# A change to a kernel

A Trainium2 kernel in raw Bass. Each change is traced through the code before it is run; then its result is given, and at the end why.

## The inputs

From the reference program:

~~~python
kernel_name = 'mk_adaln_d1_jaxref_r4_297c4b'
~~~

The reference program's inputs, by name, type and shape:

~~~text
L0_attn_hidden_states: float32 [2, 2048, 256]
L0_attn_ln_gamma: float32 [256]
L0_attn_ln_beta: float32 [256]
L0_attn_W_qkv: float32 [768, 256]
L0_attn_b_qkv: float32 [768]
L0_attn_W_out: float32 [256, 256]
L0_attn_b_out: float32 [256]
L0_ffn_gate_w: float32 [8, 256]
L0_ffn_gate_b: float32 [8]
L0_ffn_w1: float32 [8, 256, 256]
L0_ffn_b1: float32 [8, 256]
L0_ffn_w2: float32 [8, 256, 256]
L0_ffn_b2: float32 [8, 256]
L0_ffn_w3: float32 [8, 256, 256]
L0_ffn_b3: float32 [8, 256]
L0_c: float32 [2, 256]
L0_wmod: float32 [256, 1536]
~~~

## The kernel

This version passes the check below. Parts that the changes do not touch are left out, as marked.

~~~python
import concourse.bass as bass
from concourse import mybir
from contextlib import ExitStack
P = 128
B, S, H = 2, 2048, 256
HEADS, HD = 16, 16
EXPERTS = 8
EPS = 1e-5
FLOOR = 0.25
KC = H // P
CHUNK = 512
CHUNKS = S // CHUNK
TILES = CHUNK // P
STILES = S // P
HEADROWS = B * HEADS
PARTS = 3
TERMS = 6
TROWS = TERMS * HD
HEAD_DMAS = 2 * TERMS
VW = 32
C_COND, C_BQK, C_LNG, C_LNB = 0, 4, 8, 10
C_EB = 12
C_IOTA = 44
NCOLS = 52
R_BV, R_BO, R_GB = 0, H, 2 * H
NROWS = 2 * H + EXPERTS
SA, CA, GA, SB_, CB, GB = range(6)
M_CA, M_SA, M_GA, M_GB = range(4)
def build(nc, x, cols, rows, wmod, wqkv_t, wout_t, gate_t, w1, w2, w3, b3, ident, ident_b, out):
    f32, f32r, bf16, u32 = mybir.dt.float32, mybir.dt.float32r, mybir.dt.bfloat16, mybir.dt.uint32
    ALU, ACT, AX = mybir.AluOpType, mybir.ActivationFunctionType, mybir.AxisListType
    ds = bass.ds
    ctx = ExitStack()
    def sb(name, shape, dt=f32):
        return ctx.enter_context(nc.sbuf_tensor(name, shape, dt))
    def sem(name):
        return ctx.enter_context(nc.semaphore(name))
    with ctx:
        q_parts = nc.dram_tensor("q_parts", [PARTS, HEADROWS * HD, S], bf16, kind="Internal").ap()
        k_parts = nc.dram_tensor("k_parts", [PARTS, HEADROWS * HD, S], bf16, kind="Internal").ap()
# ... lines 41 to 58 left out
        at = [0]
        def piece(n):
            at[0] += n
            return small[:, at[0] - n:at[0]]
        stats2 = piece(B * TILES * 6).rearrange("p (t n) -> p t n", n=6)
        mv2 = piece(B * TILES * 2).rearrange("p (t n) -> p t n", n=2)
# ... lines 65 to 74 left out
        free_at_first = piece(3)
        ctx_sum = [piece(TILES * (HD + 1)).rearrange("p (t n) -> p t n", t=TILES) for _ in range(2)]
        rec = [piece(4) for _ in range(B)]
        logits = sb("logits", [P, STILES, B, EXPERTS])
        mparts = [sb(f"mparts{n}", [P, PARTS, TILES], bf16) for n in range(2)]
        mrows = [sb(f"mrows{n}", [PARTS * TILES, P], bf16) for n in range(2)]
        b3g = sb("b3g", [P, B, H])
        early = ExitStack()
        def sb_early(name, shape, dt=f32):
            return early.enter_context(nc.sbuf_tensor(name, shape, dt))
        vall = sb_early("vall", [P, HEADROWS * STILES * HD])
        pall = sb_early("pall", [P, STILES * CHUNK])
        q6 = sb_early("q6", [P, 2, S], bf16)
        k6 = sb_early("k6", [P, 2, S], bf16)
        vs = sb_early("vs", [P, 2, STILES, VW])
        acc_sb = sb_early("acc_sb", [P, 2, CHUNK])
        xr = sb_early("xr", [P, B, H])
# ... lines 92 to 94 left out
        def sb_late(name, shape, dt=f32):
            return late.enter_context(nc.sbuf_tensor(name, shape, dt))
# ... lines 97 to 100 left out
        with nc.sbuf_tensor("call", [P, HEADROWS * STILES * HD], f32) as call:
# ... lines 102 to 104 left out
        late.close()
        v_heads = vall[:, :].rearrange("p (g t d) -> p g t d", t=STILES, d=HD)
        ctx_q = call[:, :].rearrange("p (n d) -> p n d", d=HD)
        ctx_h = call[:, :].rearrange("p (b h t d) -> p b h t d", b=B, h=HEADS, d=HD)
        s1 = call[:, :].rearrange("p (u b n) -> p u b n", u=4, b=B)
        h_tile = s1[:, 0].rearrange("p b (t f) -> p b t f", f=H)
# ... lines 111 to 118 left out
        t3v = t3[:, :].rearrange("p (u n) -> p u n", u=4)
        k6f = k6[:, :, :].bitcast(f32)
        wqkv = t3[:, 2 * TILES * H:2 * TILES * H + KC * 3 * H].rearrange("p (k n) -> p k n", k=KC)
        c_tile = [k6f[:, b].rearrange("p (t f) -> p t f", f=H) for b in range(B)]
        z_tile = [t3v[:, b].rearrange("p (t f) -> p t f", f=H) for b in range(B)]
        hc_t = ctx_t = [t3v[:, 2 + b].rearrange("p (k s) -> p k s", k=KC) for b in range(B)]
        cwt = [t3v[:, 2 + n, 0:CHUNK] for n in range(2)]
        h_full = t3v[:, 0].rearrange("p (n s) -> p n s", n=2)
        cond_b = t3v[:, 0, 0:KC * B * P].rearrange("p (k b n) -> p k b n", k=KC, b=B)
        gtmp = t3v[:, 1].rearrange("p (a n) -> p a n", a=2)
        GATES = STILES * B * EXPERTS
        gate_wide = [call[:, n * GATES:(n + 1) * GATES].rearrange("p (t e) -> p t e", e=EXPERTS) for n in range(4)]
        gate_slim = [call[:, 4 * GATES + n * STILES * B:4 * GATES + (n + 1) * STILES * B] for n in range(4)]
        gate_p = logits[:, :, :, :].rearrange("p t b e -> p (t b) e")
        gate_w = cw[:, :, :, :].rearrange("p t b e -> p (t b) e")
        GATE_PARTS = [slice(0, (CHUNKS - 1) * TILES * B), slice((CHUNKS - 1) * TILES * B, STILES * B)]
        w3g = gah[:, 0, :, :]
        ps = ctx.enter_context(nc.psum_tensor("ps", [P, 8, CHUNK], f32))
        TB = (0, 6)
        MISC, ACC = 7, 6
        RING = [0, 1, 2, 0, 1, 2, 0, 1, 0, 2, 1, 0, 2, 1, 0, 2]
        BACK = [next(d for d in range(1, 17) if RING[u - d] == RING[u]) for u in range(16)]
        SCORE, ST = 0, 3
        acc_ps = ps[:, ACC, :]
        ctx_ps = ps[:, MISC, :].rearrange("p (t g n) -> p t g n", t=TILES, g=4)
        mt_ps = ps[0:PARTS * TILES, MISC, 0:P // 2].bitcast(bf16)
        cols_in = sem("cols_in")
        const_in = sem("const_in")
        x_in = [sem(f"x_in{n}") for n in range(2)]
        wmod_in = [sem(f"wmod_in{n}") for n in range(2)]
        sig_done = sem("sig_done")
        cond_done = sem("cond_done")
        ca_mm = sem("ca_mm")
        mod_mm = sem("mod_mm")
        gates_done = sem("gates_done")
        fixed_done = sem("fixed_done")
        dve_step = sem("dve_step")
        pool_step = sem("pool_step")
        var_ready = sem("var_ready")
        std_ready = sem("std_ready")
        ln1_done = sem("ln1_done")
        h_ready = sem("h_ready")
        h_first = sem("h_first")
        xr_step = sem("xr_step")
        xr_done = sem("xr_done")
        rest_ready = sem("rest_ready")
        rest_own = sem("rest_own")
        ca_ready = sem("ca_ready")
        ga_copied = sem("ga_copied")
        nmr_ready = sem("nmr_ready")
        y_ready = sem("y_ready")
        xt_mm = sem("xt_mm")
        xn_ready = sem("xn_ready")
        qk_mm = sem("qk_mm")
        v_mm = sem("v_mm")
        part1_ready = sem("part1_ready")
        parts_ready = sem("parts_ready")
        v_ready = sem("v_ready")
        parts_out = [sem(f"parts_out{b}") for b in range(B)]
        head_in = [sem(f"head_in{s}") for s in range(2)]
        v_staged = sem("v_staged")
        scores_mm = sem("scores_mm")
        max_done = sem("max_done")
        top_done = sem("top_done")
        m_parts = sem("m_parts")
        mt_mm = sem("mt_mm")
        mt_copied = sem("mt_copied")
# ... lines 186 to 193 left out
        ctx_done = sem("ctx_done")
        c_copied = sem("c_copied")
        ct_mm = sem("ct_mm")
        ct_ready = sem("ct_ready")
        proj_mm = sem("proj_mm")
        proj_read = sem("proj_read")
        z_ready = sem("z_ready")
        ht_mm = sem("ht_mm")
        ht_ready = sem("ht_ready")
        gate_mm = sem("gate_mm")
        gl_read = sem("gl_read")
        logits_less = sem("logits_less")
        gate_exp = sem("gate_exp")
# ... lines 207 to 224 left out
        CONSTS = 7 * 16
        STEPS = HEADROWS * CHUNKS
        QUADS = STILES // 4
        OPS = 4 * TILES
        FLAT = EXPERTS * CHUNKS
        def wait_apart(eng, semaphore, value):
            eng.wait_ge(semaphore, value)
            eng.nop(nofuse=True)
        def on_two(ap, n):
            return ap.unsqueeze(1).to_broadcast([P, n, ap.shape[1]])
        block = ctx.enter_context(nc.Block())
        @block.sync
        def _(sp):
# ... lines 238 to 255 left out
            def store_parts(c, b):
                sp.wait_ge(parts_ready, c * (4 * B) + 4 * (b + 1))
                for o in range(4):
                    row = (b * KC + o % KC) * P
                    dst = (q_parts, k_parts)[o // KC][:, row:row + P, ds(c * CHUNK, CHUNK)]
                    sp.dma_start(dst.rearrange("r p s -> p r s"), parts[:, b, o]).then_inc(parts_out[b], 16)
# ... lines 262 to 264 left out
            def load_head(g, s):
                for term, (qr, kr) in enumerate(((0, 0), (0, 1), (0, 2), (1, 0), (1, 1), (2, 0))):
                    for dst, src, r in ((q6, q_parts, qr), (k6, k_parts, kr)):
                        sp.dma_start(dst[term * HD:(term + 1) * HD, s, :],
                                     src[r, ds(g * HD, HD), :]).then_inc(head_in[s], 16)
            def load_m(n, par, s, c):
                sp.wait_ge(mt_copied, n + 1)
                for r in range(PARTS):
                    sp.dma_start(q6[TROWS + r:TROWS + r + 1, s, c * CHUNK:(c + 1) * CHUNK],
                                 mrows[par][r * TILES:(r + 1) * TILES, :]).then_inc(m_in[par], 16)
# ... lines 275 to 280 left out
            def steps(i, first, last):
                for s in range(2):
                    if not (last and s == 1):
                        if not (first and s == 0):
                            sp.wait_ge(st_mm, (i * 2 + s) * (CHUNKS * STILES))
                        load_head(i * 2 + (s + 1), 1 - s)
                    for c in range(CHUNKS):
                        if last and s == 1 and c == CHUNKS - 1:
                            continue
                        n = i * (2 * CHUNKS) + (s * CHUNKS + c)
                        load_m(n + 1, (c + 1) % 2, (s + (c + 1) // CHUNKS) % 2, (c + 1) % CHUNKS)
# ... lines 292 to 295 left out
            def load_weights(e):
                for l, w in enumerate((w1, w2, w3)):
                    sp.dma_start(raw[:, l], w[e].rearrange("(k p) n -> p k n", p=P)).then_inc(raw_in, 16)
# ... lines 299 to 311 left out
        def _(pe):
# ... lines 313 to 364 left out
            def scores(n, s, c, u):
                t, kb = u // 4, u % 4
                if not (isinstance(n, int) and n == 0 and u < 3):
                    pe.wait_ge(max_done, n * OPS + (u - BACK[u] + 1))
                q0 = c * CHUNK + t * P
                mm(ps[:, SCORE + RING[u], :], q6[0:TROWS, s, q0:q0 + P],
                   k6[0:TROWS, s, kb * CHUNK:(kb + 1) * CHUNK], start=True, stop=True).then_inc(scores_mm, 1)
            def m_transpose(n, par):
                pe.wait_ge(m_parts, n + 1)
                nc.tensor.transpose(mt_ps, mparts[par][:, :, :].rearrange("p r t -> p (r t)"),
                                    idb[:, :]).then_inc(mt_mm, 1)
            def pv(n, s, q):
                pe.wait_ge(exp_done, n * STILES + 4 * (q + 1))
                if q == 0 and not (isinstance(n, int) and n == 0):
                    pe.wait_ge(acc_out, n)
                for j in range(4):
                    k = 4 * q + j
                    last = mm(ps[32 * j:32 * (j + 1), ACC, :], vs[:, s, k, :], prob[:, k, :],
                              start=(q == 0), stop=(q == QUADS - 1))
                last.then_inc(pv_mm, 1)
            def ctx_out(n, par):
                pe.wait_ge(acc_out, n + 1)
                for t in range(TILES):
                    last = nc.tensor.transpose(ps[:, MISC, t * P:(t + 1) * P], acc_sb[:, par, t * P:(t + 1) * P],
                                               idf[:, :])
                last.then_inc(ctx_mm, 1)
            def steps(i, first, last):
                for s in range(2):
                    for c in range(CHUNKS):
# ... lines 394 to 402 left out
                        for q in range(QUADS):
                            for j in range(4):
                                k = 4 * q + j
                                if not (step0 and k < 3):
                                    pe.wait_ge(exp_done, n * STILES + (k - BACK[k] + 1))
                                mm(ps[:, ST + RING[k], :], k6[0:TROWS + PARTS, s, k * P:(k + 1) * P],
                                   q6[0:TROWS + PARTS, s, c * CHUNK:(c + 1) * CHUNK],
                                   start=True, stop=True).then_inc(st_mm, 1)
# ... lines 411 to 421 left out
                            if q == QUADS - 1 and not step0:
# ... lines 423 to 426 left out
                                ctx_out(n - 1, (c + 1) % 2)
            pe.wait_ge(fixed_done, 1)
            pe.wait_ge(head_in[0], HEAD_DMAS * 16)
            pe.wait_ge(part1_ready, 4 * B * CHUNKS)
# ... lines 431 to 444 left out
            def front(c, first):
                for b in range(B):
                    pe.wait_ge(c_copied, c * B + (b + 1))
                    if b == 0 and not (isinstance(c, int) and c < 2):
                        pe.wait_ge(gl_read, (c - 1) * B)
                    for k in range(KC):
                        for t in range(TILES):
# ... lines 452 to 464 left out
            def back(c):
                for b in range(B):
                    pe.wait_ge(z_ready, c * B + (b + 1))
                    for k in range(KC):
                        for t in range(TILES):
                            last = nc.tensor.transpose(ps[:, TB[b] + k, t * P:(t + 1) * P],
                                                       z_tile[b][:, t, k * P:(k + 1) * P], idf[:, :])
                    last.then_inc(ht_mm, 1)
                for b in range(B):
                    pe.wait_ge(ht_ready, c * (2 * B) + 2 * (b + 1))
# ... lines 475 to 488 left out
            def cw_transpose(m):
                c, b = m // B, m % B
                pe.wait_ge(cw_done, 1 if c < CHUNKS - 1 else 2)
                if m >= 2:
                    pe.wait_ge(cwt_ready, m - 1)
                for t in range(TILES):
                    last = nc.tensor.transpose(ps[0:EXPERTS, 6 + m % 2, t * P:(t + 1) * P],
                                               cw[:, c * TILES + t, b, :], idf[:, :])
                last.then_inc(cwt_mm, 1)
            cw_transpose(0)
            for m in range(B * CHUNKS):
# ... lines 500 to 504 left out
                for t in range(TILES):
                    last = mm(ps[:, 2 + 2 * (m % 2) + t // 2, (t % 2) * H:(t % 2 + 1) * H],
                              cwt[m % 2][:, t * P:(t + 1) * P], b3g[:, m % B, :], start=True, stop=True)
                last.then_inc(b3_mm, 1)
            def three(o, stationary, moving):
                n = 0
                for k in range(KC):
                    for a, m in ((0, 0), (1, 0), (0, 1)):
                        last = mm(o, stationary[a](k), moving[m](k), start=(n == 0), stop=(n == 3 * KC - 1))
                        n += 1
                return last
            pe.wait_ge(ht_low, B * KC * CHUNKS)
            with pe.Fori(0, EXPERTS // 2) as e2:
                for s in range(2):
                    wait_apart(pe, w_split, e2 * 2 + (s + 1))
                    with pe.Fori(0, CHUNKS) as c:
                        f = e2 * (2 * CHUNKS) + c + s * CHUNKS
                        for b in range(B):
                            for fo in range(KC):
                                pe.wait_ge(relu_out, f * 8 + (2 * b + fo + 1))
                                three(ps[:, 2 * b + fo, :],
                                      [lambda k, w=w: w[:, s, 0, k, fo * P:(fo + 1) * P] for w in (wx_h, wx_l)],
                                      [lambda k, h=h: h[:, k, b, ds(c * CHUNK, CHUNK)] for h in (ht_h, ht_l)]
                                      ).then_inc(h_mm, 1)
                        for b in range(B):
                            pe.wait_ge(low_out, f * 8 + (2 * b + 4))
                            for fo in range(KC):
                                three(ps[:, 2 * b + fo, :],
                                      [lambda k, w=w: w[:, s, 1, k, fo * P:(fo + 1) * P] for w in (wx_h, wx_l)],
                                      [lambda k, h=h: h[:, 0, b, k, :] for h in (hid_h, hid_l)]).then_inc(h_mm, 1)
                        for b in range(B):
                            pe.wait_ge(low_out, f * 8 + (4 + 2 * b + 4))
                            for u in range(2):
                                pe.wait_ge(l3_out, f * 4 + (2 * b + u + 1))
                                for t in (2 * u, 2 * u + 1):
                                    last = three(ps[:, 4 + 2 * b + u, (t % 2) * H:(t % 2 + 1) * H],
                                                 [lambda k, h=h: h[:, 1, b, k, t * P:(t + 1) * P]
                                                  for h in (hid_h, hid_l)],
                                                 [lambda k, w=w: w[:, s, 2 + b, k, :] for w in (wx_h, wx_l)])
                                last.then_inc(l3_mm, 1)
        @block.scalar
        def _(act):
            act.wait_ge(cols_in, 16)
            nc.scalar.activation(sig, cs[:, C_COND:C_COND + 4], ACT.Exp, scale=-1.0).then_inc(sig_done, 1)
            def leave_psum():
                act.wait_ge(mod_mm, 1)
                for b in range(B):
                    for m, i in ((M_GA, GA), (M_GB, GB)):
                        nc.scalar.activation(mod[:, b, m], ps[:, 3 * b + i // 2, (i % 2) * H:(i % 2 + 1) * H], ACT.Copy)
                cview = ps[:, 6, 0:2 * KC * B].rearrange("p (m k b) -> p m k b", m=2, k=KC)
                nc.scalar.activation(modc[:, :, :, :], cview, ACT.Copy).then_inc(ga_copied, 1)
            def root(nth):
                act.wait_ge(var_ready, nth + 1)
                nc.scalar.activation(std2, var2, ACT.Sqrt).then_inc(std_ready, 1)
            def first_centred(c):
                act.wait_ge(nmr_ready, c + 1)
                for b in range(B):
                    for t in range(TILES):
                        n = b * TILES + t
                        x_t = xs[:, b, ds(c * TILES + t, 1), :].rearrange("p t f -> p (t f)")
                        last = nc.scalar.activation(h_tile[:, b, t, :], x_t, ACT.Identity,
                                                    scale=rstd2[:, n:n + 1], bias=nmr2[:, n:n + 1])
                    last.then_inc(ln1_done, 1)
            def transposed(c, b):
                act.wait_ge(xt_mm, c * B + (b + 1))
                for k in range(KC):
                    nc.scalar.activation(xn_t[:, b, k, :], ps[:, k, :], ACT.Identity,
                                         scale=cs[:, C_LNG + k:C_LNG + k + 1],
                                         bias=cs[:, C_LNB + k:C_LNB + k + 1]).then_inc(xn_ready, 1)
            def projected(c, b, o, first):
                act.wait_ge(qk_mm, c * (4 * B) + (4 * b + o + 1))
                if b == 1:
                    act.wait_ge(rest_own, c * 4 + (o + 1))
                elif not first:
                    act.wait_ge(rest_ready, c * 4 + (o - 3))
                bias = cs[:, C_BQK + o:C_BQK + o + 1]
                nc.scalar.activation(qk_f[:, o, :], ps[:, 2 + o, :], ACT.Identity, bias=bias)
                nc.scalar.activation(parts[:, b, o, 0, :], ps[:, 2 + o, :], ACT.Identity,
                                     bias=bias).then_inc(part1_ready, 1)
# ... lines 584 to 604 left out
            def acc_copy(n, par):
                act.wait_ge(pv_mm, (n + 1) * QUADS)
                nc.scalar.activation(acc_sb[:, par, :], acc_ps, ACT.Copy).then_inc(acc_out, 1)
            def m_copy(n, par, fresh, in_place):
                if not fresh:
                    act.wait_ge(m_in[par], in_place)
                act.wait_ge(mt_mm, n + 1)
                nc.scalar.activation(mrows[par][:, :], mt_ps, ACT.Copy).then_inc(mt_copied, 1)
            def steps(i, first, last):
                for s in range(2):
                    for c in range(CHUNKS):
                        n = i * (2 * CHUNKS) + (s * CHUNKS + c)
                        step0 = first and s == 0 and c == 0
                        for k in range(STILES):
# ... lines 619 to 621 left out
                            nc.scalar.activation(prob[:, k, :], ps[:, ST + RING[k], :], ACT.Exp,
                                                 scale=HD ** -0.5).then_inc(exp_done, 1)
                            if k == 4 and not step0:
                                if not (first and s == 0 and c < 3):
# ... lines 626 to 641 left out
            def front(c):
                for b in range(B):
                    if not (isinstance(c, int) and c == 0):
                        wait_apart(act, ct_mm, (c - 1) * B + (b + 1))
                    nc.scalar.activation(c_tile[b].rearrange("p t (h d) -> p h t d", d=HD),
                                         ctx_h[:, b, :, ds(c * TILES, TILES), :], ACT.Copy).then_inc(c_copied, 1)
                for b in range(B):
                    act.wait_ge(ct_mm, c * B + (b + 1))
# ... lines 650 to 654 left out
            def gate_exponent(part):
                act.wait_ge(logits_less, part + 1)
                n = GATE_PARTS[part]
                nc.scalar.activation(gate_p[:, n], gate_p[:, n], ACT.Exp).then_inc(gate_exp, 1)
            def back(c, last=False):
# ... lines 660 to 663 left out
                for b in range(B):
                    wait_apart(act, ht_mm, c * B + (b + 1))
                    for k in range(KC):
                        nc.scalar.activation(hc_t[b][:, k, :], ps[:, TB[b] + k, :], ACT.Identity,
# ... lines 668 to 686 left out
                    act.wait_ge(b3_mm, m - 1)
                nc.scalar.activation(cwt[m % 2][0:EXPERTS], ps[0:EXPERTS, 6 + m % 2, :], ACT.Copy).then_inc(cwt_ready, 1)
            act.wait_ge(acc_init, B * CHUNKS)
            with act.Fori(0, EXPERTS // 2) as e2:
                for s in range(2):
                    with act.Fori(0, CHUNKS) as c:
                        f = e2 * (2 * CHUNKS) + c + s * CHUNKS
                        for j in range(8):
                            l, b, fo = j // 4, j // 2 % 2, j % 2
                            bank, bias = ps[:, 2 * b + fo, :], exb[:, s, KC * l + fo:KC * l + fo + 1]
                            act.wait_ge(h_mm, f * 8 + (j + 1))
                            nc.scalar.activation(hid_h[:, l, b, fo, :], bank, ACT.Relu, bias=bias)
                            act.wait_ge(low_out, f * 8 + (j + 1))
                            nc.scalar.activation(h_full[:, j % 2, :], bank, ACT.Relu,
                                                 bias=bias).then_inc(relu_out, 1)
        @block.vector
        def _(dve):
            v = nc.vector
            count = [0]
            def step(ins):
                ins.then_inc(dve_step, 1)
                count[0] += 1
                dve.wait_ge(dve_step, count[0])
            dve.wait_ge(cols_in, 16)
            dve.wait_ge(sig_done, 1)
            step(v.tensor_scalar(mneg, sig, 1.0, None, ALU.add))
            step(v.reciprocal(mres, mneg))
            step(v.tensor_tensor(silu, mres, cs[:, C_COND:C_COND + 4], ALU.mult))
            for k in range(KC):
                v.tensor_copy(cond_b[:, k], silu[:, k * B:(k + 1) * B].unsqueeze(2).to_broadcast([P, B, P])
                              ).then_inc(cond_done, 1)
            step(v.memset(vs[:, :, :, HD:VW], 0.0))
            step(v.memset(b3g[:, :, :], 0.0))
            v.memset(k6[96:128, :, :], 1.0)
            v.memset(vs[:, :, :, HD:HD + 1], 1.0).then_inc(fixed_done, 1)
            LN = 7
            def normalise(src, b, at, nth):
                if b is None:
                    st, ag, rt, vr, sd = stats2, mv2, rstd2, var2, std2
                else:
                    st, ag, rt, vr, sd = stats[b], mv[b], rstd[b], var[b], std[b]
                tiles = B * TILES if b is None else TILES
                for t in range(tiles):
                    last = v.bn_stats(st[:, t, :], src(t))
                last.then_inc(dve_step, 1)
                wait_apart(dve, dve_step, at + 1)
                for t in range(tiles):
                    last = v.bn_aggr(ag[:, t, :], st[:, t, :])
                last.then_inc(dve_step, 1)
                dve.wait_ge(dve_step, at + 2)
                v.tensor_scalar(vr, ag[:, :, 1], EPS, None, ALU.add).then_inc(var_ready, 1)
                dve.wait_ge(std_ready, nth + 1)
                v.reciprocal(rt, sd).then_inc(dve_step, 1)
                dve.wait_ge(dve_step, at + 3)
                v.tensor_tensor(sd, rt, rt, ALU.mult).then_inc(dve_step, 1)
                dve.wait_ge(dve_step, at + 4)
                v.tensor_tensor(sd, sd, vr, ALU.mult).then_inc(dve_step, 1)
                dve.wait_ge(dve_step, at + 5)
                v.tensor_scalar(sd, sd, -0.5, 1.5, ALU.mult, ALU.add).then_inc(dve_step, 1)
                dve.wait_ge(dve_step, at + 6)
                v.tensor_tensor(rt, rt, sd, ALU.mult).then_inc(dve_step, 1)
                dve.wait_ge(dve_step, at + 7)
            def normalise_pair(src, at, nth):
                normalise(lambda t: src(t // TILES, t % TILES), None, at, nth)
            def centred(dst, src, b, t):
                return v.tensor_scalar(dst, src, mv[b][:, t, 0:1], rstd[b][:, t:t + 1], ALU.subtract, ALU.mult)
            def x_tile(b, t):
                return xs[:, b, ds(t, 1), :].rearrange("p t f -> p (t f)")
            LN1 = LN + 1
            def first_norm(c, at):
                normalise_pair(lambda b, t: x_tile(b, c * TILES + t), at, c * 2)
                v.scalar_tensor_tensor(nmr2, mv2[:, :, 0], -1.0, rstd2, ALU.mult, ALU.mult).then_inc(nmr_ready, 1)
                v.tensor_copy(mean1[:, :, ds(c * TILES, TILES)], mv2[:, :, 0].rearrange("p (b t) -> p b t", b=B))
                v.tensor_copy(rstd1[:, :, ds(c * TILES, TILES)], rstd2.rearrange("p (b t) -> p b t", b=B))
            def second_norm(c, at):
                def h_of(b, t):
                    if t == 0:
                        if not (isinstance(c, int) and c == 0):
                            wait_apart(dve, h_ready, c * B + (b + 1 - B))
                    return h_tile[:, b, t, :]
                normalise_pair(h_of, at, c * 2 + 1)
                for b in range(B):
                    for t in range(TILES):
                        last = centred(y_tile[:, b, t, :], h_tile[:, b, t, :], b, t)
                    last.then_inc(y_ready, 1)
            def split(c, b, at, first=False):
                for o in range(4):
                    if b == 0:
                        left = rest_v
                        if not (first and o == 0):
                            wait_apart(dve, parts_ready, c * (4 * B) + o)
                        dve.wait_ge(part1_ready, c * (4 * B) + (o + 1))
                        v.tensor_tensor(left, qk_f[:, o, :], parts[:, b, o, 0, :], ALU.subtract).then_inc(rest_own, 1)
                        dve.wait_ge(rest_own, c * 4 + (o + 1))
                    else:
                        left = rest[o]
                        dve.wait_ge(rest_ready, c * 4 + (o + 1))
                    v.tensor_copy(parts[:, b, o, 1, :], left).then_inc(dve_step, 1)
                    dve.wait_ge(dve_step, at + o + 1)
                    v.tensor_tensor(parts[:, b, o, 2, :], left, parts[:, b, o, 1, :],
                                    ALU.subtract).then_inc(parts_ready, 1)
                for u in range(2):
                    dve.wait_ge(v_mm, c * (2 * B) + (2 * b + u + 1))
                    v.tensor_tensor(
                        v_heads[:, b * HEADS:(b + 1) * HEADS, ds(c * TILES + 2 * u, 2), :].rearrange(
                            "p h t d -> p t h d"),
                        ps[:, 6 + u, :].rearrange("p (t h d) -> p t h d", t=2, d=HD),
                        on_two(rs[:, R_BV:R_BV + H], 2).rearrange("p t (h d) -> p t h d", d=HD),
                        ALU.add).then_inc(v_ready, 1)
            NORMS, SPLITS = 2 * LN, B * 4
            def pair(c, at, first):
                first_norm(c + 1, at)
                at += LN
                if not first:
                    split(c - 1, 1, at)
                    at += 4
                split(c, 0, at, first)
                second_norm(c + 1, at + 4)
            dve.wait_ge(x_in[0], 16 * B)
            base = count[0]
            first_norm(0, base)
            count[0] = base + LN
            dve.wait_ge(ca_mm, 1)
            for b in range(B):
                def blk(i):
                    return ps[:, 3 * b + i // 2, (i % 2) * H:(i % 2 + 1) * H]
                v.tensor_scalar(mod[:, b, M_CA], blk(CA), 1.0, None, ALU.add)
                last = v.tensor_copy(mod[:, b, M_SA], blk(SA))
            last.then_inc(ca_ready, 1)
            dve.wait_ge(ca_ready, 1)
            for b in range(B):
                dve.wait_ge(ln1_done, b + 1)
                h = h_tile[:, b]
                step(v.tensor_tensor(h, h, on_two(mod[:, b, M_CA], TILES), ALU.mult))
                v.tensor_tensor(h, h, on_two(mod[:, b, M_SA], TILES), ALU.add).then_inc(h_first, 1)
            dve.wait_ge(h_first, B)
            dve.wait_ge(x_in[1], 16 * B * (CHUNKS - 1))
            base = count[0]
            second_norm(0, base)
            base += LN
            dve.wait_ge(const_in, CONSTS)
            pair(0, base, True)
            base += NORMS + 4
            with dve.Fori(1, CHUNKS - 1) as c:
                pair(c, c * (NORMS + SPLITS) + (base - (NORMS + SPLITS)), False)
            base += (NORMS + SPLITS) * (CHUNKS - 2)
            split(CHUNKS - 2, 1, base)
            split(CHUNKS - 1, 0, base + 4)
            base += SPLITS
            dve.wait_ge(ga_copied, 1)
            count[0] = base
            v.tensor_scalar(modc[:, 1], modc[:, 1], 1.0, None, ALU.add)
            for b in range(B):
                g2 = mod[:, b, M_GA:M_GB + 1].rearrange("p m f -> p (m f)")
                v.tensor_scalar(gtmp[:, 0], g2, 0.0, 2.0, ALU.is_ge, ALU.mult)
                step(v.tensor_scalar(gtmp[:, 1], g2, -1.0, FLOOR, ALU.mult, ALU.max))
                step(v.tensor_tensor(gtmp[:, 1], g2, gtmp[:, 1], ALU.max))
                step(v.scalar_tensor_tensor(g2, gtmp[:, 0], -1.0, gtmp[:, 1], ALU.add, ALU.mult))
                v.tensor_tensor(gah[:, b, 0], mod[:, b, M_GA], mod[:, b, M_CA], ALU.mult)
                step(v.tensor_tensor(gtmp[:, 0, 0:H], mod[:, b, M_SA], rs[:, R_BO:R_BO + H], ALU.add))
                step(v.tensor_tensor(gah[:, b, 1], gtmp[:, 0, 0:H], mod[:, b, M_GA], ALU.mult))
                v.tensor_tensor(b3g[0:EXPERTS, b], b3s[:, :], mod[0:EXPERTS, b, M_GB], ALU.mult).then_inc(gates_done, 1)
            base = count[0]
            split(CHUNKS - 1, 1, base)
            base += 4
            def maximum(n, par, o):
                dve.wait_ge(scores_mm, n * OPS + (o + 1))
                if o == 0 and not (isinstance(n, int) and n < 2):
                    dve.wait_ge(top_done, n - 1)
                v.tensor_reduce(mx[par][:, o // 4, o % 4:o % 4 + 1], ps[:, SCORE + RING[o], :],
                                AX.X, ALU.max).then_inc(max_done, 1)
            def top(n, par, fresh):
                dve.wait_ge(max_done, (n + 1) * OPS)
                if not fresh:
                    dve.wait_ge(m_parts, n - 1)
                v.tensor_reduce(mtop[par], mx[par], AX.X, ALU.max).then_inc(top_done, 1)
            def context_sum(n, par):
                dve.wait_ge(ctx_mm, n + 1)
                if not (isinstance(n, int) and n < 2):
                    dve.wait_ge(ctx_done, n - 1)
                v.tensor_reduce(ctx_sum[par], ctx_ps[:, :, :, 0:HD + 1].rearrange("p t g n -> p t n g"),
                                AX.X, ALU.add).then_inc(ctx_read, 1)
            def context_rec(n, par):
                dve.wait_ge(ctx_read, n + 1)
                v.reciprocal(rec[par], ctx_sum[par][:, :, HD]).then_inc(rec_ready, 1)
            def steps(i, first, last):
                for s in range(2):
                    for c in range(CHUNKS):
                        n = i * (2 * CHUNKS) + (s * CHUNKS + c)
                        for o in range(OPS):
                            if not (last and s == 1 and c >= 2):
                                maximum(n + 2, c % 2, o)
                            if o == 1 and not (last and s == 1 and c == CHUNKS - 1):
                                top(n + 1, (c + 1) % 2, first and s == 0 and c == 0)
                            if not (first and s == 0 and c < 2):
                                if o == 3:
                                    context_sum(n - 2, c % 2)
                                elif o == 5:
                                    context_rec(n - 2, c % 2)
            for n in range(2):
                for o in range(OPS):
                    maximum(n, n, o)
                if n == 0:
                    top(0, 0, True)
            steps(0, True, False)
            with dve.Fori(1, HEADROWS // 2 - 1) as i:
                steps(i, False, False)
            steps(HEADROWS // 2 - 1, False, True)
            for n in (STEPS - 2, STEPS - 1):
                context_sum(n, n % 2)
                context_rec(n, n % 2)
            def proj_add(c, at):
                for b in range(B):
                    dve.wait_ge(proj_mm, c * B + (b + 1))
                    for u in range(2):
                        xt = xs[:, b, ds(c * TILES + 2 * u, 2), :]
                        last = v.tensor_tensor(xt, xt, ps[:, 2 + 2 * b + u, :].rearrange("p (t f) -> p t f", f=H),
                                               ALU.add)
                    last.then_inc(proj_read, 1)
                wait_apart(dve, proj_read, c * B + B)
                normalise_pair(lambda b, t: x_tile(b, c * TILES + t), at, c + 2 * CHUNKS)
                for b in range(B):
                    for t in range(TILES):
                        last = centred(z_tile[b][:, t, :], x_tile(b, c * TILES + t), b, t)
                    last.then_inc(z_ready, 1)
            def gate_logits(c):
                for b in range(B):
                    dve.wait_ge(gate_mm, c * B + (b + 1))
                    v.tensor_tensor(logits[:, ds(c * TILES, TILES), b, :],
                                    ps[:, b, 0:TILES * EXPERTS].rearrange("p (t e) -> p t e", e=EXPERTS),
                                    on_two(rs[:, R_GB:R_GB + EXPERTS], TILES), ALU.add).then_inc(gl_read, 1)
            dve.wait_ge(xr_done, HEADROWS // 2)
            left, where, one, two = gate_wide
            highest, at_highest, total, inv = gate_slim
            def over(a):
                return a.unsqueeze(2).to_broadcast([P, a.shape[1], EXPERTS])
            def gate_less(part):
                n = GATE_PARTS[part]
                step(v.tensor_reduce(highest[:, n], gate_p[:, n], AX.X, ALU.max))
                v.tensor_tensor(gate_p[:, n], gate_p[:, n], over(highest[:, n]), ALU.subtract).then_inc(logits_less, 1)
            def gate_choose(part):
                n = GATE_PARTS[part]
                g_, l_, w_, o_, t_ = (a[:, n] for a in (gate_p, left, where, one, two))
                iota = on_two(cs[:, C_IOTA:C_IOTA + EXPERTS], n.stop - n.start)
                dve.wait_ge(gate_exp, part + 1)
                step(v.tensor_reduce(total[:, n], g_, AX.X, ALU.add))
                step(v.reciprocal(inv[:, n], total[:, n]))
                step(v.tensor_tensor(l_, g_, over(inv[:, n]), ALU.mult))
                step(v.tensor_copy(g_, l_))
                for chosen in (o_, t_):
                    step(v.tensor_reduce(highest[:, n], l_, AX.X, ALU.max))
                    step(v.tensor_tensor(w_, l_, over(highest[:, n]), ALU.is_lt))
                    step(v.scalar_tensor_tensor(w_, w_, float(EXPERTS), iota, ALU.mult, ALU.add))
                    step(v.tensor_reduce(at_highest[:, n], w_, AX.X, ALU.min))
                    step(v.tensor_tensor(chosen, iota, over(at_highest[:, n]), ALU.is_equal))
                    if chosen is o_:
                        step(v.scalar_tensor_tensor(l_, o_, -2.0, l_, ALU.mult, ALU.add))
                wide = [P, n.stop - n.start, EXPERTS]
                v.tensor_tensor(o_, o_, g_[:, :, 0:1].to_broadcast(wide), ALU.mult)
                step(v.tensor_tensor(t_, t_, g_[:, :, 1:2].to_broadcast(wide), ALU.mult))
                v.tensor_tensor(gate_w[:, n], o_, t_, ALU.add).then_inc(cw_done, 1)
            proj_add(0, base)
            with dve.Fori(1, CHUNKS - 1) as c:
                gate_logits(c - 1)
                wait_apart(dve, ht_mm, c * B)
                proj_add(c, c * LN + base)
            gate_logits(CHUNKS - 2)
            dve.wait_ge(gl_read, B * (CHUNKS - 1))
            dve.wait_ge(c_copied, B * CHUNKS)
            count[0] = base + LN * (CHUNKS - 1)
            gate_less(0)
            dve.wait_ge(ht_mm, (CHUNKS - 1) * B)
            proj_add(CHUNKS - 1, count[0])
            count[0] += LN
            gate_choose(0)
            gate_logits(CHUNKS - 1)
            dve.wait_ge(gl_read, B * CHUNKS)
            gate_less(1)
            gate_choose(1)
            for m in range(B * CHUNKS):
                c, b = m // B, m % B
                dve.wait_ge(b3_mm, m + 1)
                for u in range(2):
                    xt = xs[:, b, c * TILES + 2 * u:c * TILES + 2 * u + 2, :]
                    last = v.tensor_tensor(xt, xt, ps[:, 2 + 2 * (m % 2) + u, :].rearrange(
                        "p (t f) -> p t f", f=H), ALU.add)
                last.then_inc(acc_init, 1)
            dve.wait_ge(acc_init, B * CHUNKS)
            v.memset(free_at_first[:, 0:1], 0.0).then_inc(relu_out, 4)
            v.memset(free_at_first[:, 1:2], 0.0).then_inc(l3_out, 4)
            v.memset(free_at_first[:, 2:3], 0.0).then_inc(low_out, 2)
            with dve.Fori(0, EXPERTS // 2) as e2:
                for s in range(2):
                    with dve.Fori(0, CHUNKS) as c:
                        f = e2 * (2 * CHUNKS) + c + s * CHUNKS
                        for j in range(8):
                            l, b, fo = j // 4, j // 2 % 2, j % 2
                            dve.wait_ge(relu_out, f * 8 + (4 + j + 1))
                            v.tensor_tensor(hid_l[:, l, b, fo, :], h_full[:, j % 2, :],
                                            hid_h[:, l, b, fo, :].bitcast(f32), ALU.subtract).then_inc(low_out, 1)
                        for b in range(B):
                            for u in range(2):
                                dve.wait_ge(l3_mm, f * 4 + (2 * b + u + 1))
                                for t in (2 * u, 2 * u + 1):
                                    tile = xs[:, b, ds(c * TILES + t, 1), :].rearrange("p t f -> p (t f)")
                                    w = cw[:, ds(c * TILES + t, 1), b, ds(e2 * 2 + s, 1)].rearrange(
                                        "p t e -> p (t e)")
                                    last = v.scalar_tensor_tensor(
                                        tile, ps[:, 4 + 2 * b + u, (t % 2) * H:(t % 2 + 1) * H], w, tile,
                                        ALU.mult, ALU.add)
                                last.then_inc(l3_out, 1)
        @block.gpsimd
        def _(pool):
            g = nc.gpsimd
            pool.wait_ge(ca_ready, 1)
            def modulate(c, b, at):
                h = h_tile[:, b]
                pool.wait_ge(ln1_done, c * B + (b + 1))
                g.tensor_tensor(h, h, on_two(mod[:, b, M_CA], TILES), ALU.mult).then_inc(pool_step, 1)
                pool.wait_ge(pool_step, at)
                g.tensor_tensor(h, h, on_two(mod[:, b, M_SA], TILES), ALU.add).then_inc(h_ready, 1)
            def leave(c, o, first):
                if not first:
                    pool.wait_ge(parts_ready, c * (4 * B) + (o + 1 - 4 * B + 4))
                pool.wait_ge(part1_ready, c * (4 * B) + (4 + o + 1))
                g.tensor_tensor(rest[o], qk_f[:, o, :], parts[:, 1, o, 0, :], ALU.subtract).then_inc(rest_ready, 1)
            def pair(c, first, last):
                if not last:
                    for b in range(B):
                        modulate(c + 1, b, c * B + (b + 1))
                for o in range(4):
                    leave(c, o, first)
            pair(0, True, False)
            with pool.Fori(1, CHUNKS - 1) as c:
                pair(c, False, False)
            pair(CHUNKS - 1, False, True)
            base = B * (CHUNKS - 1)
            def stage_v(gi, s):
                g.tensor_copy(vs[:, s, :, 0:HD], v_heads[:, ds(gi, 1), :, :].rearrange(
                    "p g t d -> p (g t) d")).then_inc(v_staged, 1)
            def residual(i):
                for b in range(B):
                    x_t = xs[:, b, ds(i * 1, 1), :].rearrange("p t f -> p (t f)")
                    r = xr[:, b]
                    wide = [P, H]
                    chain = ((r, x_t, mean1[:, b, ds(i * 1, 1)].to_broadcast(wide), ALU.subtract),
# ... lines 1033 to 1039 left out
            STEP = 5
            def m_prepare(n, par, fresh):
                at = n * STEP + base
                if not fresh:
                    pool.wait_ge(mt_mm, n - 1)
                wait_apart(pool, top_done, n + 1)
                pa = mparts[par]
                g.tensor_scalar(mneg, mtop[par], -1.0, None, ALU.mult).then_inc(pool_step, 1)
                wait_apart(pool, pool_step, at + 1)
                g.tensor_copy(pa[:, 0, :], mneg).then_inc(pool_step, 1)
# ... lines 1050 to 1057 left out
            def context(n, par):
                wait_apart(pool, rec_ready, n + 1)
                g.tensor_tensor(ctx_q[:, ds(n * TILES, TILES), :], ctx_sum[par][:, :, 0:HD],
                                rec[par].unsqueeze(2).to_broadcast([P, TILES, HD]),
                                ALU.mult).then_inc(ctx_done, 1)
            def steps(i, first, last):
# ... lines 1064 to 1076 left out
            pool.wait_ge(v_ready, 2 * B * CHUNKS)
            pool.wait_ge(fixed_done, 1)
            stage_v(0, 0)
            m_prepare(0, 0, True)
# ... lines 1081 to 1120 left out
            PER = 9
# ... lines 1122 to 1128 left out
def kernel(**inputs):
# ... lines 1130 to 1134 left out
    def columns(v):
        return v.reshape(-1, KC, P).transpose(2, 0, 1).reshape(P, -1)
    def repeated(v):
        return np.broadcast_to(v.reshape(1, -1), (P, v.size))
    cond = a["c"].reshape(B, KC, P).transpose(2, 1, 0).reshape(P, KC * B)
    cols = np.concatenate([cond, columns(a["attn_b_qkv"][:2 * H]), columns(a["attn_ln_gamma"]),
# ... lines 1141 to 1153 left out
    aps = {n: nc.dram_tensor(n, v.shape, mybir.dt.from_np(v.dtype), kind="ExternalInput").ap()
           for n, v in arrays.items()}
    out = nc.dram_tensor("out", (B, S, H), mybir.dt.float32, kind="ExternalOutput").ap()
    build(nc, out=out, **aps)
    return run_bass_kernel_spmd(nc, [arrays], core_ids=[0]).results[0]["out"]
~~~

## The check

Each version is built for the chip and then run in the instruction-level simulator with its race detector on. The run must end, and the outputs must be finite and agree with the reference within bounds. A version can fail by a data race, a semaphore race, a deadlock, NaN or inf, wrong values, a read of memory that it has not written, or a refusal by the build. The simulator fills memory that was never written with NaN and refuses most reads of bytes that still belong to an earlier tile. The race detector takes semaphore waits and drains, with what follows from them, as order. Queue order serves between TensorE's matmuls and transposes, except in the row-tile case below; on another engine it does not order a compute instruction's write after an earlier compute instruction's read, whatever the distance. It also counts as data races, when nothing orders them, two engines on one PSUM bank and 32-partition quadrant, reads included; two matmuls from different row tiles of one tiling mode into one bank and quadrant; and two Pool instructions in which different Q7 cores both read or both write the same 16 partitions, the cores being counted from each operand's start partition. A wait on an engine's compute instruction covers its earlier compute instructions. Most reads of SBUF or PSUM bytes last written under another tensor's name are refused, padding included.

## Change 1, to the kernel above

~~~diff
--- before.py
+++ after.py
@@ -715,12 +715,8 @@
             for k in range(KC):
                 v.tensor_copy(cond_b[:, k], silu[:, k * B:(k + 1) * B].unsqueeze(2).to_broadcast([P, B, P])
                               ).then_inc(cond_done, 1)
-            step(v.memset(vs[:, :, :, HD:VW], 0.0))
-            step(v.memset(b3g[:, :, :], 0.0))
-            v.memset(k6[96:128, :, :], 1.0)
-            v.memset(vs[:, :, :, HD:HD + 1], 1.0).then_inc(fixed_done, 1)
             LN = 7
-            def normalise(src, b, at, nth):
+            def normalise(src, b, at, nth, between=None):
                 if b is None:
                     st, ag, rt, vr, sd = stats2, mv2, rstd2, var2, std2
                 else:
@@ -729,6 +725,8 @@
                 for t in range(tiles):
                     last = v.bn_stats(st[:, t, :], src(t))
                 last.then_inc(dve_step, 1)
+                if between:
+                    at += between(at + 1)
                 wait_apart(dve, dve_step, at + 1)
                 for t in range(tiles):
                     last = v.bn_aggr(ag[:, t, :], st[:, t, :])
@@ -746,8 +744,8 @@
                 dve.wait_ge(dve_step, at + 6)
                 v.tensor_tensor(rt, rt, sd, ALU.mult).then_inc(dve_step, 1)
                 dve.wait_ge(dve_step, at + 7)
-            def normalise_pair(src, at, nth):
-                normalise(lambda t: src(t // TILES, t % TILES), None, at, nth)
+            def normalise_pair(src, at, nth, between=None):
+                normalise(lambda t: src(t // TILES, t % TILES), None, at, nth, between)
             def centred(dst, src, b, t):
                 return v.tensor_scalar(dst, src, mv[b][:, t, 0:1], rstd[b][:, t:t + 1], ALU.subtract, ALU.mult)
             def x_tile(b, t):
@@ -834,6 +832,7 @@
             split(CHUNKS - 1, 0, base + 4)
             base += SPLITS
             dve.wait_ge(ga_copied, 1)
+            dve.wait_ge(fixed_done, 1)
             count[0] = base
             v.tensor_scalar(modc[:, 1], modc[:, 1], 1.0, None, ALU.add)
             for b in range(B):
@@ -895,7 +894,7 @@
             for n in (STEPS - 2, STEPS - 1):
                 context_sum(n, n % 2)
                 context_rec(n, n % 2)
-            def proj_add(c, at):
+            def proj_add(c, at, between=None):
                 for b in range(B):
                     dve.wait_ge(proj_mm, c * B + (b + 1))
                     for u in range(2):
@@ -904,7 +903,7 @@
                                                ALU.add)
                     last.then_inc(proj_read, 1)
                 wait_apart(dve, proj_read, c * B + B)
-                normalise_pair(lambda b, t: x_tile(b, c * TILES + t), at, c + 2 * CHUNKS)
+                normalise_pair(lambda b, t: x_tile(b, c * TILES + t), at, c + 2 * CHUNKS, between)
                 for b in range(B):
                     for t in range(TILES):
                         last = centred(z_tile[b][:, t, :], x_tile(b, c * TILES + t), b, t)
@@ -947,17 +946,22 @@
                 v.tensor_tensor(gate_w[:, n], o_, t_, ALU.add).then_inc(cw_done, 1)
             proj_add(0, base)
             with dve.Fori(1, CHUNKS - 1) as c:
-                gate_logits(c - 1)
-                wait_apart(dve, ht_mm, c * B)
-                proj_add(c, c * LN + base)
-            gate_logits(CHUNKS - 2)
-            dve.wait_ge(gl_read, B * (CHUNKS - 1))
-            dve.wait_ge(c_copied, B * CHUNKS)
-            count[0] = base + LN * (CHUNKS - 1)
-            gate_less(0)
-            dve.wait_ge(ht_mm, (CHUNKS - 1) * B)
-            proj_add(CHUNKS - 1, count[0])
-            count[0] += LN
+                def logits_before(at):
+                    gate_logits(c - 1)
+                    wait_apart(dve, ht_mm, c * B)
+                    return 0
+                proj_add(c, c * LN + base, logits_before)
+            def less_before(at):
+                gate_logits(CHUNKS - 2)
+                dve.wait_ge(gl_read, B * (CHUNKS - 1))
+                dve.wait_ge(c_copied, B * CHUNKS)
+                count[0] = at
+                gate_less(0)
+                dve.wait_ge(ht_mm, (CHUNKS - 1) * B)
+                return 1
+            base += LN * (CHUNKS - 1)
+            proj_add(CHUNKS - 1, base, less_before)
+            count[0] = base + LN + 1
             gate_choose(0)
             gate_logits(CHUNKS - 1)
             dve.wait_ge(gl_read, B * CHUNKS)
@@ -998,6 +1002,10 @@
         @block.gpsimd
         def _(pool):
             g = nc.gpsimd
+            g.memset(vs[:, :, :, HD + 1:VW], 0.0)
+            g.memset(vs[:, :, :, HD:HD + 1], 1.0)
+            g.memset(b3g[:, :, :], 0.0)
+            g.memset(k6[96:128, :, :], 1.0).then_inc(fixed_done, 1)
             pool.wait_ge(ca_ready, 1)
             def modulate(c, b, at):
                 h = h_tile[:, b]
~~~

### Trace

1. The hunks, in order.
- Hunk 1: removes four VectorE memsets (`vs` columns HD:VW, `b3g`, `k6[96:128]`, `vs` column HD with `fixed_done`); two `dve_step` increments go with them. `normalise` gains `between`.
- Hunk 2: `at += between(at + 1)` after the `bn_stats` increment.
- Hunk 3: `normalise_pair` passes `between` on.
- Hunk 4: `dve.wait_ge(fixed_done, 1)` before the gate section that writes `b3g[0:EXPERTS, b]`.
- Hunks 5 and 6: `proj_add` passes `between` on.
- Hunk 7: `gate_logits`, the waits on `ht_mm`, `gl_read`, `c_copied`, and `gate_less(0)` move between `bn_stats` and `bn_aggr` of the next chunk. Touches `dve_step`, PSUM banks 0 to 5, `logits`, `z_tile`, `highest`.
- Hunk 8: four memsets on Pool: `vs[..., 17:32]`, `vs[..., 16:17]`, `b3g`, `k6[96:128]` with `fixed_done`.

2. Removed `step` calls. `count[0]` before `first_norm(0, base)` drops from 5 to 3. Every later `at` derives from `count[0]` or `base`. Does any printed line name a fixed `dve_step` value? None does; only the vector block uses it in the printed code. The two removed waits ordered the zero fill of `vs` before the ones column; the new zero fill starts at `HD + 1`, so the two no longer overlap.

3. Count through `between` in the loop. Let b0 be `base` after `base += 4`. `proj_add(0, b0)` ends at b0+7. Trip c=1: at=b0+7, `bn_stats` brings b0+8, `logits_before` returns 0, wait for b0+8, end at b0+14. Trip c=2 ends at b0+21. The loop counts are unchanged.

4. Last chunk. `base += LN * 3` gives b0+21. `bn_stats` brings b0+22. `less_before(b0+22)` sets `count[0]` to b0+22; the one `step` in `gate_less(0)` increments to b0+23 and waits for 23. It returns 1, so at=b0+22, and `wait_apart` asks for b0+23, already reached. `bn_aggr` gives 24 = at+2, and the last multiply gives 29 = at+7. `count[0] = base + LN + 1` = b0+29. The numbers agree.

5. Could the wait for b0+23 be met by different increments? The `bn_stats` increment (22) is never waited on alone; the reduce adds 23 on the same engine, and 23 needs both. The check says a wait on an instruction covers earlier ones, so `bn_aggr` reads `st` after the writes. No semaphore race arises.

6. `stats2` and `xs` hazards. `bn_stats` of chunk c overwrites `st` after the waits at+2..at+7 of chunk c-1, which cover the earlier `bn_aggr`. It reads `xs` after `wait_apart(dve, proj_read, c * B + B)`. `bn_aggr` overwrites `mv2`, which `centred` of chunk c-1 read; the `proj_read` wait is on a later VectorE instruction and covers those reads.

7. `z_tile` overwrite. `centred` of chunk c writes `z_tile[b]`, which `back(c-1)` transposes, with `ht_mm` reaching c·2 after both b. For c=1 the wait is 2, for c=2 it is 4, for c=3 `dve.wait_ge(ht_mm, (CHUNKS - 1) * B)` is 6. Each still stands before `centred`.

8. Deadlock on TensorE order. VectorE now waits for `proj_mm` ≥ 2c+2 before `gate_logits(c - 1)` raises `gl_read` to 2c. Does `front(c)` need that value? It waits `pe.wait_ge(gl_read, (c - 1) * B)`: none for c<2, 2 for c=2, 4 for c=3. `gl_read`=2 comes from `gate_logits(0)` in trip 1, and 4 from `gate_logits(1)` in trip 2, both before `proj_add(c)` needs `proj_mm`. The value (c-1)·B means `front(c)` needs only the gate of chunk c-2. The calls of `front` and `back` are left out, as is the end of `back`. In the order front(c) then back(c-1), VectorE needs `proj_mm` then `gate_mm`, which is the new order. `c_copied` ≥ 8 is already required by `front(3)` at b=1 (`c * B + (b + 1)` = 8), so that wait costs nothing.

9. PSUM banks. `gate_logits` reads banks 0 and 1; `TB = (0, 6)` makes `back` write banks 0,1 and 6,7. `back(c)` waits `z_ready` ≥ 2c+1, raised by `centred` of chunk c, which follows `gate_logits(c - 1)` on VectorE and so covers its read. `front(c+1)` waits `gl_read` ≥ 2c, which `gate_logits(c - 1)` raises. `front(c)` against `gate_logits(c - 1)`: the gate matmul sits in `back`, left out; `gate_mm` orders it. The projection banks 2 to 5 are now read earlier than before relative to the gates, under the same `proj_mm` wait.

10. `gate_less(0)`. It reads `logits` rows 0:24 after `gl_read` ≥ 6 and writes `highest` in `call` after `c_copied` ≥ 8, both kept. `gate_logits(3)` writes rows 24:32, disjoint. ScalarE `gate_exponent(0)` waits `logits_less` ≥ 1; that increment needs only `gate_mm` ≥ 6 and `proj_mm` ≥ 8. ScalarE's `Sqrt` for this chunk needs `var_ready`, which follows `ht_mm` ≥ 6. The order of these ScalarE calls is left out. `logits_less` moved later than `proj_mm` ≥ 8, which depends on `ct_ready` from ScalarE `front(3)`; `front(3)` also raises `c_copied` to 8, which the old `gate_less(0)` needed, so `gate_exponent(0)` already came after that copy.

11. Pool memsets, legality. All targets are SBUF: `vs` and `b3g` fp32, `k6` bf16 from partition 96 for 32 partitions. GpSimd lists `memset` among its operations.

12. Pool memsets against each other. The Trainium skill, GPSIMD Engine Reference, warns that consecutive Pool instructions are no barrier between Q7 cores. The three 128-partition memsets start at 0, so core k writes partitions 16k to 16k+15 in each, on disjoint bytes. The fourth starts at partition 96. The check counts cores from each operand's start partition, so cores 0 and 1 write partitions 96–111 and 112–127. In `g.memset(b3g[:, :, :], 0.0)` and both `vs` memsets, cores 6 and 7 write those same partitions. Is there a wait between them? No line: the four instructions are back to back, and the first wait, `pool.wait_ge(ca_ready, 1)`, comes after. The check's rule speaks of the same 16 partitions and names no shared bytes, so separate tensors do not close it. Before the change Pool had no printed instruction starting at 96. This matches the stated race.

13. Consumers. TensorE and `stage_v` wait `fixed_done` ≥ 1; VectorE now waits for it before writing `b3g[0:EXPERTS, b]`. The increment sits on the last memset, which covers the earlier three. `load_head` writes `k6` partitions 0:96, disjoint from 96:128. Later Pool instructions on 128 partitions (`modulate`) precede `pool.wait_ge(fixed_done, 1)` and write partitions 96–127 with cores 6 and 7, with no printed order after the `k6` memset: a second instance of the same pair.

14. Weighing. Counts, PSUM banks and the printed cross-engine waits close. The `k6[96:128]` memset on Pool, unordered after three memsets from partition 0, meets the Q7 rule at the start of the run on every schedule. The remaining doubt is whether the rule needs common bytes; its wording names partitions only. The forecast is a data race there.

Verdict before the run: it fails with a data race (chance of passing: 27 in 100).

### Result

The version failed with a data race.

~~~text
RaceCondition: Serialization hazard (Pool instruction with Q7 core 6 writing SBUF partitions 96-111 then Pool instruction with Q7 core 0 writing SBUF partitions 96-111): the earlier instruction is Pool instruction #7 and engine Pool is only synchronized with Pool instructions through #4 when the current instruction issues; two Q7 cores both reading, or both writing, the same 16 SBUF partitions at the same time can corrupt data and hang the Pool engine (seen on trn2 hardware). Make the Pool engine wait for the earlier instruction's completion before it issues the current one.
Earlier instruction:
I-8678 :  PL Memset out=[dt.float32@b3g_set:[[512, 128], [1, 512]]] mode=Const constant=0 
Current instruction:
I-8679 :  PL Memset out=[dt.bfloat16@k6_set+393216:[[4096, 32], [1, 4096]]] mode=Const constant=16256  update:S[fixed_done]++1
~~~

## Trying a fix

Step 12 found it: #7 is the `b3g` memset, whose core 6 writes partitions 96-111; the current `k6[96:128]` memset puts core 0 there, with Pool synchronized only through #4. Step 13 adds `modulate`. The `k6` memset needs waits on both sides; placed first, it needs one.

~~~diff
--- before.py
+++ after.py
@@ -153,4 +153,5 @@
         gates_done = sem("gates_done")
         fixed_done = sem("fixed_done")
+        ones_done = sem("ones_done")
         dve_step = sem("dve_step")
         pool_step = sem("pool_step")
@@ -1003,8 +1004,9 @@
         def _(pool):
             g = nc.gpsimd
+            g.memset(k6[96:128, :, :], 1.0).then_inc(ones_done, 1)
+            wait_apart(pool, ones_done, 1)
             g.memset(vs[:, :, :, HD + 1:VW], 0.0)
             g.memset(vs[:, :, :, HD:HD + 1], 1.0)
-            g.memset(b3g[:, :, :], 0.0)
-            g.memset(k6[96:128, :, :], 1.0).then_inc(fixed_done, 1)
+            g.memset(b3g[:, :, :], 0.0).then_inc(fixed_done, 1)
             pool.wait_ge(ca_ready, 1)
             def modulate(c, b, at):
~~~

The wait on `ones_done` orders the only printed Pool write that starts at partition 96 before every later one, `modulate` included; the other three memsets start at 0, so their cores match. `fixed_done` still reaches 1 after all four. One semaphore is added and no existing count moves. The risk left is a second fault in the moved gate work, whose TensorE and ScalarE order rests partly on left-out lines; steps 8 to 10 make that unlikely. Chance of passing: 82 in 100.

The patched version passed the check.

The run confirms that one completion wait after the `k6` memset, now first, clears the reported race and that no second fault shows in the simulator; the patched version was not run on a chip. The patch cures the fault. It gives up the overlap of the `k6` memset with the other three and keeps all four on Pool. The pair of `k6` memset and `modulate`, and the moved gate work, were not run alone.

## Why change 1 failed

The deciding rule comes from the check and the message: two different Q7 cores must not both write, or both read, the same 16 partitions unordered, shared bytes or not. In the kernel before the change these memsets ran on VectorE, outside the rule. The message reports corruption and hangs seen on trn2 hardware; the wait added is a completion wait, which is real order on Pool.

The trace in hindsight. Step 12 decided it. The `dve_step` counts recompute: 5 to 3, then b0+29 after the last chunk. The doubt in step 14 is settled: common bytes are not needed, since `b3g` and `k6` are separate tensors. The second pair of step 13, `k6` memset against `modulate`, was not run alone; the patched version lacks it, because `wait_apart(pool, ones_done, 1)` stands between the two. Steps 8, 9 and 10 rested on left-out call orders of `front`, `back` and `gate_exponent`; the patched version keeps those lines unchanged and passed, so the moved gate work holds in the simulator.

To carry over. When an instruction moves to Pool, map each Q7 core to its 16 partitions from each operand's start, and do the same for the earlier and later Pool instructions, even on other tensors. Where different cores would both read or both write the same 16 partitions, look for a wait on the earlier instruction's completion before the later one issues.
